# A change to a kernel

A Trainium2 kernel in raw Bass. Each change is traced through the code before it is run; then its result is given, and at the end why.

## The inputs

The reference program's inputs, by name, type and shape:

~~~text
L0_attn_a_hidden_states: float32 [4, 1024, 128]
L0_attn_a_attention_mask: int32 [4, 256]
L0_attn_a_ln_attn_g: float32 [128]
L0_attn_a_ln_attn_b: float32 [128]
L0_attn_a_Wq: float32 [128, 128]
L0_attn_a_bq: float32 [128]
L0_attn_a_Wk: float32 [128, 128]
L0_attn_a_bk: float32 [128]
L0_attn_a_Wv: float32 [128, 128]
L0_attn_a_bv: float32 [128]
L0_attn_a_ln_conv_g: float32 [128]
L0_attn_a_ln_conv_b: float32 [128]
L0_attn_a_conv_w: float32 [128, 32, 4]
L0_attn_a_conv_b: float32 [128]
L0_attn_a_ln_boom_g: float32 [128]
L0_attn_a_ln_boom_b: float32 [128]
L0_attn_a_Wb: float32 [512, 128]
L0_attn_a_bb: float32 [512]
L0_attn_a_Wu: float32 [128, 512]
L0_attn_a_bu: float32 [128]
L0_attn_b_w_in: float32 [384, 128]
L0_attn_b_w_out: float32 [128, 128]
L0_ffn_Wg: float32 [8, 128, 512]
L0_ffn_Wu: float32 [8, 128, 512]
L0_ffn_Wd: float32 [8, 512, 128]
~~~

## The kernel

This version passes the check below. Parts that the changes do not touch are left out, as marked.

~~~python
from contextlib import ExitStack
import concourse.bass as bass
import numpy as np
from concourse import mybir
F32 = mybir.dt.float32
F32R = mybir.dt.float32r
BF16 = mybir.dt.bfloat16
I32 = mybir.dt.int32
BF16_NP = mybir.dt.np(BF16)
ALU = mybir.AluOpType
ACT = mybir.ActivationFunctionType
AX = mybir.AxisListType
P = 128
D = 128
B, S = 4, 1024
TOK = B * S
NT = 512
TILES = TOK // NT
SUB = NT // P
BLK = S // P
# ... lines 21 to 24 left out
CH = EXPERTS * FFN // P
WCOLS = EXPERTS * FFN
HEADS, HD = 16, 8
HG = 4
NG = HEADS // HG
UNITS = B * NG
PARTS = 3
QK_ROWS = PARTS * PARTS * HD
AL_ROWS = 12
K1 = QK_ROWS + AL_ROWS
K2 = K1 + PARTS
MROWS = HG * SUB
SCALE = float(np.float32(1.0) / np.sqrt(np.float32(HD)))
# ... lines 38 to 44 stand in the diff
PAR_ROWS = 15
T_Q, T_K, T_V, T_BOOM, T_DOWN, T_CONV, T_IN, T_OUT = 0, 1, 2, 3, 7, 11, 15, 18
T_COUNT = 19
def build(nc, ap):
    x_in, out = ap["hidden"], ap["out"]
    with ExitStack() as ctx:
        def sb(name, shape, dt=F32, stack=ctx):
            return stack.enter_context(nc.sbuf_tensor(name, shape, dt))
        def sem(name):
            return ctx.enter_context(nc.semaphore(name))
# ... lines 55 to 66 left out
        wout = sb("wout", [P, D])
        half = sb("half", [P, BLK])
        eps = sb("eps", [P, BLK])
        zeros = sb("zeros", [P, BLK])
        zcol = sb("zcol", [P, 1])
        fence = sb("fence", [P, 1])
        st = sb("st", [P, BLK, 6])
        mv = sb("mv", [P, BLK, 2])
        lnw = sb("lnw", [P, 8, BLK])
        ntok = sb("ntok", [P, NT])
        ps = ctx.enter_context(nc.psum_tensor("ps", [P, 8, NT], F32))
        with ExitStack() as pa:
            raw = [sb(f"raw{m}", [P, S], F32, pa) for m in range(3)]
# ... lines 80 to 84 left out
            rinv = sb("rinv", [P, S], F32, pa)
            a0_tok = sb("a0_tok", [P, S], F32, pa)
            hc_tok = sb("hc_tok", [P, S], F32, pa)
            a0T = sb("a0T", [P, S], F32, pa)
            hT = sb("hT", [P, TAPS - 1 + S], F32, pa)
            h2T = sb("h2T", [P, S], F32, pa)
            cq = sb("cq", [P, S], F32, pa)
            pq = sb("pq", [P, S], F32, pa)
# ... lines 93 to 99 left out
        with ExitStack() as pt:
            qs = [sb(f"qs{i}", [K2, HG, S], BF16, pt) for i in range(2)]
            ks = [sb(f"ks{i}", [K2, HG, S], BF16, pt) for i in range(2)]
            vp = sb("vp", [P, 2, BLK, HG, 32], F32, pt)
            v_tok = sb("v_tok", [P, BLK, D], F32, pt)
            pr = sb("pr", [P, 2, HG, NT], F32, pt)
            ctxt = sb("ctxt", [P, BLK, D], F32, pt)
# ... lines 107 to 113 stand in the diff
            v_out = sb("v_out", [P, TILES, NT], F32, pp)
        qkd = [nc.dram_tensor(n, (PARTS, D, TOK), BF16, kind="Internal").ap() for n in ("qd", "kd")]
        vd = nc.dram_tensor("vd", (TOK, D), F32, kind="Internal").ap()
        md = nc.dram_tensor("md", (2, 2, PARTS, MROWS, P), BF16, kind="Internal").ap()
        names = """x_loaded small_loaded zeros pool_setup conv_loaded
            wraw_T wt_ready par_T par_ready rinv_ready
            raw_loaded split_hi split_lo
            a_st a_mv a_pool a_tokd a_toka a_T a_copyD a_hT a_conv a_a1 a_T5 a_st5 a_mv5 a_n5 a_n5d
            a_T7 a_h2 a_qkv a_d8 a_a2 a_T9 a_st9 a_mv9 a_n9 a_n9d a_T10 a_h3 a_up a_gel a_dn a_y a_T13
            a_x1 stored""".split()
        s = {n: sem(n) for n in names}
        FF_NAMES = "st mv rs norm xT xhi xlo gate up silu prod hhi hlo dn y_done y_out yT xadd".split()
# ... lines 126 to 133 stand in the diff
            return ps[:, n, :]
        def xs(blk, n=1):
            return x[:, bass.ds(blk * P + NT, n * P)]
        def col(r):
            return par[:, r:r + 1]
        def W(slot, n=1):
            return wt[:, slot * P:(slot + n) * P]
# ... lines 141 to 162 left out
        def store_qkv(sp):
            with sp.Fori(0, TILES) as t:
                sp.wait_ge(G["third"], t * 2 + 2)
                sp.wait_ge(G["second"], t * 2 + 2)
                sp.wait_ge(G["first"], t * 2 + 2)
                for m in range(2):
                    sp.dma_start(qkd[m].rearrange("i f t -> f i t")[:, :, bass.ds(t * NT, NT)],
                                 qkp[:, bass.ds(t, 1), m, :, :].rearrange("p a i t -> p (a i) t")
                                 ).then_inc(G["stored"], 16)
                sp.wait_ge(G["vcopy"], t + 1)
                sp.dma_start(vd.rearrange("(n p) d -> p n d", p=P)[:, bass.ds(t * SUB, SUB), :],
                             v_out[:, bass.ds(t, 1), :].rearrange("p a (n d) -> p (a n) d", d=D)
# ... lines 175 to 226 stand in the diff
        def _(sp):
            for b in range(B):
                sp.dma_start(x[:, (SUB + b * BLK) * P:(SUB + b * BLK + BLK) * P].rearrange("p (n d) -> p n d", d=D),
                             x_blk[:, b * BLK:(b + 1) * BLK, :]).then_inc(s["x_loaded"], 16)
            with sp.Fori(0, B) as b:
                sp.wait_ge(s["split_lo"], b * 3 + 1)
                for m in range(3):
                    n = 2 if m < 2 else BLK
                    sp.dma_start(raw[m][:, :].rearrange("p (n f) -> p n f", n=n),
                                 ffn_src[m][:, bass.ds(b * n, n), :]).then_inc(s["raw_loaded"], 16)
            sp.wait_ge(s["a_x1"], TILES)
            store_qkv(sp)
            attention_loads(sp)
            sp.wait_ge(T["xadd"], 2 * B)
            sp.wait_ge(FS[1]["xadd"], TILES + 1)
            sp.dma_start(o_blk, x[:, NT:].rearrange("p (n d) -> p n d", d=D)).then_inc(s["stored"], 16)
            sp.wait_ge(s["stored"], 16)
        @block.gpsimd
        def _(pool):
# ... lines 246 to 252 left out
            setup(g.affine_select(out=ident[:], in_=ident[:], compare_op=ALU.not_equal, fill=1.0, base=0,
# ... lines 254 to 256 left out
            for gr in range(GROUPS):
                r = slice(gr * GW, (gr + 1) * GW)
# ... lines 259 to 267 left out
            for mask, sign in ((mask_qk, 1), (mask_kq, -1)):
                setup(g.memset(a0_tok[:, 0:P], 0.0))
                setup(g.affine_select(out=a0_tok[:, 0:P], in_=a0_tok[:, 0:P], compare_op=ALU.is_ge, fill=NEG,
                                      base=0, pattern=[[-sign, P]], channel_multiplier=sign))
                setup(g.tensor_copy(mask[:], a0_tok[:, 0:P]))
            def rstd(base, wait, n_wait, first):
                pool.wait_ge(wait, n_wait)
                done = [0]
                def link(ins):
                    done[0] += 1
                    ins.then_inc(s["a_pool"], 1)
                    pool.wait_ge(s["a_pool"], base + done[0])
# ... lines 280 to 288 left out
                src = 6 if first else 1
# ... lines 290 to 292 left out
            with pool.Fori(0, B) as b:
# ... lines 294 to 298 left out
                for m in range(3):
                    g.tensor_tensor(w_lo[m][:, bass.ds(b * S, S)], raw[m][:],
                                    w_hi[m][:, bass.ds(b * S, S)].bitcast(F32), ALU.subtract).then_inc(s["split_lo"], 1)
# ... lines 302 to 321 left out
        def _(pe):
            def transpose4(dst, src):
                for j in range(SUB):
                    mm = pe.transpose(dst[:, j * P:(j + 1) * P], src[:, j * P:(j + 1) * P], ident[:])
                return mm
            pe.wait_ge(s["pool_setup"], 8)
            pe.wait_ge(s["small_loaded"], 16 * N_SMALL)
            for t in range(T_COUNT):
                src = convx[:, t - T_CONV, :] if T_CONV <= t < T_IN else wraw[:, (t if t < T_CONV else t - 4) * P:(t + 1 if t < T_CONV else t - 3) * P]
                mm = pe.transpose(bank(t // 4)[:, (t % 4) * P:(t % 4 + 1) * P], src, ident[:])
# ... lines 332 to 335 left out
            with pe.Fori(0, B) as b:
# ... lines 337 to 341 left out
                for u in range(2):
                    pe.wait_ge(s["a_hT"], b * 2 + u + 1)
                    for k in range(TAPS):
                        mm = pe.matmul(bank(4 + u), W(T_CONV + k), hT[:, u * NT + k:u * NT + k + NT],
# ... lines 346 to 381 left out
            def ffn(f):
# ... lines 383 to 389 left out
                def down(h, c):
# ... lines 391 to 394 left out
                    mm = pe.matmul(dst, w_lo[2][:, w], h_hi[:, c % 2, :], start=False, stop=(c == CH - 1))
                    mm.then_inc(f["y_done"] if c == CH - 1 else f["dn"], 1)
                def pair(i, last):
                    for h in range(2):
                        t = i * 2 + h
                        end = last and h == 1
                        for c in range(CH):
# ... lines 402 to 414 left out
                            if c == 16 and not end:
                                pe.wait_ge(f["xadd"], t + 1)
                                pe.wait_ge(f["norm"], t * SUB + 2 * SUB)
                                transpose4(bank(7), ntok).then_inc(f["xT"], 1)
                pe.wait_ge(f["norm"], SUB)
                transpose4(bank(7), ntok).then_inc(f["xT"], 1)
# ... lines 421 to 428 left out
                pe.wait_ge(f["xadd"], TILES + 1)
            def project():
                def tile(h, t, last):
                    pe.wait_ge(G["xlo"], t + 1)
                    for m in range(2):
                        w = slice(m * D, (m + 1) * D)
# ... lines 435 to 438 left out
                    w = slice(2 * D, 3 * D)
                    for j in range(SUB):
                        tok = slice(j * P, (j + 1) * P)
                        dst = bank(4 + h)[:, tok]
                        pe.matmul(dst, xn_hi[:, h, tok], win_hi[:, w], start=True, stop=False)
                        pe.matmul(dst, xn_lo[:, h, tok], win_hi[:, w], start=False, stop=False)
                        mm = pe.matmul(dst, xn_hi[:, h, tok], win_lo[:, w], start=False, stop=True)
                    mm.then_inc(G["v"], 1)
                    if not last:
                        pe.wait_ge(G["norm"], t * SUB + 2 * SUB)
                        transpose4(bank(7), ntok).then_inc(G["xT"], 1)
                        pe.wait_ge(G["third"], t * 2 + 2)
                        pe.wait_ge(G["vcopy"], t + 1)
                pe.wait_ge(G["norm"], SUB)
                transpose4(bank(7), ntok).then_inc(G["xT"], 1)
                with pe.Fori(0, TILES // 2 - 1) as i:
                    tile(0, i * 2, False)
                    tile(1, i * 2 + 1, False)
# ... lines 457 to 468 stand in the diff
                        diag = lo + w == keys
                        pe.matmul(ps[:, r + lo // NT, 0:w], lhs, ks[slot][0:K1, h, lo:lo + w],
                                  start=True, stop=not diag)
                    d = i * P % NT
                    pe.matmul(ps[:, r + i * P // NT, d:d + P], identb[:], mask_qk[:], start=False,
                              stop=True).then_inc(T["job"], 1)
                def maxima_T(c, n_red):
                    pe.wait_ge(T["reduced"], n_red)
                    pe.transpose(bank(7)[0:MROWS, 0:P], negm[:, c, :], ident[:]).then_inc(T["mT"], 1)
                def scores(n, slot, st, h):
                    c, j = STEPS[st]
# ... lines 480 to 486 stand in the diff
                                   qs[slot][:, h, q0:q0 + w], start=True, stop=not diag)
                    if diag:
                        mm = pe.matmul(bank(4 + k % 2)[:, 0:P], identb[:], mask_kq[:], start=False, stop=True)
                    mm.then_inc(T["scores"], 1)
                def weigh(n, slot, st):
# ... lines 492 to 499 stand in the diff
                                       stop=(j == SUB * c + SUB - 1))
                    if j == SUB * c + SUB - 1:
                        mm.then_inc(T["pv"], 1)
# ... lines 503 to 564 stand in the diff
            attention()
            ffn(FS[1])
        @block.scalar
        def _(act):
            a = nc.scalar
            load_small(act)
            act.wait_ge(s["wraw_T"], 1)
            for k in range(4):
                w = min(T_IN - 4 * k, 4) * P
                a.copy(wt[:, k * NT:k * NT + w], bank(k)[:, 0:w]).then_inc(s["wt_ready"], 1)
            for dst, src in w_in_blocks(win_hi):
                a.copy(dst, src).then_inc(s["wt_ready"], 1)
            a.copy(wout[:], bank(4)[:, 2 * P:3 * P]).then_inc(s["wt_ready"], 1)
# ... lines 578 to 582 left out
            with act.Fori(0, B) as b:
                act.wait_ge(s["a_pool"], b * PA + 9)
                for j in range(BLK):
                    a.activation(hc_tok[:, j * P:(j + 1) * P], xs(b * BLK + j), ACT.Identity,
# ... lines 587 to 592 left out
                for m in range(3):
                    a.copy(w_hi[m][:, bass.ds(b * S, S)], raw[m][:]).then_inc(s["split_hi"], 1)
# ... lines 595 to 620 left out
            def ffn(f):
                def silu(c):
                    a.activation(sg[:, c % 2, :], bank(c % 2), ACT.Silu).then_inc(f["silu"], 1)
                def split_input(h):
                    a.copy(xn_hi[:, h, :], bank(7)).then_inc(f["xhi"], 1)
                def pair(i, last):
                    for h in range(2):
                        t = i * 2 + h
                        end = last and h == 1
                        for c in range(CH):
# ... lines 631 to 637 left out
                            a.copy(h_hi[:, c % 2, :], hid[:, c % 4, :]).then_inc(f["hhi"], 1)
                            if c == 1:
                                act.wait_ge(f["y_done"], t + 1)
                                a.copy(yS[:], bank(5 - h)).then_inc(f["y_out"], 1)
# ... lines 642 to 652 left out
                a.copy(yS[:], bank(5)).then_inc(f["y_out"], 1)
            def project():
                def tile(h, t, last):
                    for m in range(2):
                        act.wait_ge(G["qk"], t * 2 + m + 1)
                        a.activation(part(t, m, 0), bank(2 * m + h), ACT.Copy,
                                     scale=SCALE if m == 0 else 1.0).then_inc(G["first"], 1)
                    act.wait_ge(G["v"], t + 1)
                    a.copy(v_out[:, bass.ds(t, 1), :].rearrange("p a n -> p (a n)"), bank(4 + h)).then_inc(G["vcopy"], 1)
                    if not last:
                        act.wait_ge(G["xT"], t + 2)
                        a.copy(xn_hi[:, 1 - h, :], bank(7)).then_inc(G["xhi"], 1)
                    for m in range(2):
                        act.wait_ge(G["rest"], t * 2 + m + 1)
                        a.copy(part(t, m, 1), qkr[:, h, m, :]).then_inc(G["second"], 1)
                act.wait_ge(G["xT"], 1)
                a.copy(xn_hi[:, 0, :], bank(7)).then_inc(G["xhi"], 1)
# ... lines 670 to 673 left out
                tile(1, TILES - 1, True)
            def attention():
                def place_values(b, g):
                    act.wait_ge(T["v_loaded"], b * 16 + 16)
                    a.copy(vp[:, g % 2, :, :, 0:HD],
                           v_tok[:, :, g * HG * HD:(g + 1) * HG * HD].rearrange("p j (h d) -> p j h d", h=HG)
# ... lines 680 to 711 stand in the diff
            ffn(FS[1])
        @block.vector
        def _(dve):
            v = nc.vector
            v.memset(zcol[:], 0.0).then_inc(s["zeros"], 1)
            dve.wait_ge(s["zeros"], 1)
# ... lines 718 to 724 left out
            for (dst, src), (hi, _) in zip(w_in_blocks(win_lo), w_in_blocks(win_hi)):
                v.tensor_tensor(dst, src, hi.bitcast(F32), ALU.subtract).then_inc(s["wt_ready"], 1)
            dve.wait_ge(s["x_loaded"], 16 * B)
            dve.wait_ge(s["par_ready"], 1)
            def stats(b, src, st_sem, mv_sem, waits):
                for j in range(BLK):
                    if j in waits:
                        dve.wait_ge(*waits[j])
                    v.bn_stats(st[:, j, :], src(j)).then_inc(st_sem, 1)
                dve.wait_ge(st_sem, b * BLK + BLK)
                v.memset(fence[:], 0.0)
                for j in range(BLK):
                    v.bn_aggr(mv[:, j, :], st[:, j, :]).then_inc(mv_sem, 1)
            with dve.Fori(0, B) as b:
                stats(b, lambda j: xs(b * BLK + j), s["a_st"], s["a_mv"], {})
                dve.wait_ge(s["a_pool"], b * PA + 9)
                for j in range(BLK):
                    v.tensor_scalar(a0_tok[:, j * P:(j + 1) * P], xs(b * BLK + j), mv[:, j, 0:1],
                                    lnw[:, 1, j:j + 1], ALU.subtract, ALU.mult).then_inc(s["a_tokd"], 1)
# ... lines 744 to 746 left out
                for u in range(2):
                    dve.wait_ge(s["a_conv"], b * 2 + u + 1)
                    dve.wait_ge(s["a_copyD"], b * 2 + u + 1)
                    v.scalar_tensor_tensor(a0T[:, u * NT:(u + 1) * NT], bank(4 + u), col(R_CONV_BIAS),
                                           a0T[:, u * NT:(u + 1) * NT], ALU.add, ALU.add).then_inc(s["a_a1"], 1)
# ... lines 752 to 754 left out
                for u in (1,):
                    for j in range(SUB, BLK):
                        v.tensor_scalar(a0_tok[:, j * P:(j + 1) * P], bank(u)[:, (j % 4) * P:(j % 4 + 1) * P],
                                        mv[:, j, 0:1], lnw[:, 1, j:j + 1], ALU.subtract, ALU.mult).then_inc(s["a_n5d"], 1)
                for u in range(2):
# ... lines 760 to 762 left out
                    v.tensor_tensor_scan(cq[:, sl], bank(4 + u), col(R_BQ).to_broadcast([P, NT]),
                                         0.0 if u == 0 else cq[:, NT - 1:NT], ALU.add, ALU.add).then_inc(s["a_d8"], 1)
# ... lines 765 to 771 left out
                    v.tensor_tensor_scan(hc_tok[:, sl], pq[:, sl], zcol[:].to_broadcast([P, NT]),
                                         0.0 if u == 0 else hc_tok[:, NT - 1:NT], ALU.add, ALU.add).then_inc(s["a_d8"], 1)
# ... lines 774 to 779 left out
                    v.tensor_tensor(a0T[:, sl], a0T[:, sl], pq[:, sl], ALU.add).then_inc(s["a_a2"], 1)
# ... lines 781 to 783 left out
                for u in (1,):
                    for j in range(SUB, BLK):
                        v.tensor_scalar(a0_tok[:, j * P:(j + 1) * P], bank(2 + u)[:, (j % 4) * P:(j % 4 + 1) * P],
                                        mv[:, j, 0:1], lnw[:, 1, j:j + 1], ALU.subtract, ALU.mult).then_inc(s["a_n9d"], 1)
# ... lines 788 to 810 left out
            def ffn(f):
# ... lines 812 to 814 left out
                def split_input(h):
                    v.tensor_tensor(xn_lo[:, h, :], bank(7), xn_hi[:, h, :].bitcast(F32),
                                    ALU.subtract).then_inc(f["xlo"], 1)
                def pair(i, last):
                    for h in range(2):
                        t = i * 2 + h
                        end = last and h == 1
                        for c in range(CH):
# ... lines 823 to 828 left out
                            v.tensor_tensor(h_lo[:, c % 2, :], hid[:, c % 4, :], h_hi[:, c % 2, :].bitcast(F32),
                                            ALU.subtract).then_inc(f["hlo"], 1)
                            if c == 5:
                                dve.wait_ge(f["yT"], t + 1)
                                v.tensor_tensor(xs(t * SUB - SUB, SUB), xs(t * SUB - SUB, SUB), bank(7),
                                                ALU.add).then_inc(f["xadd"], 1)
# ... lines 835 to 858 left out
                v.tensor_tensor(xs(TILES * SUB - SUB, SUB), xs(TILES * SUB - SUB, SUB), bank(7),
                                ALU.add).then_inc(f["xadd"], 1)
            def project():
                stats4, norm4 = norm_steps(G)
                def split_input(t, h):
                    dve.wait_ge(G["xhi"], t + 1)
                    v.tensor_tensor(xn_lo[:, h, :], bank(7), xn_hi[:, h, :].bitcast(F32),
                                    ALU.subtract).then_inc(G["xlo"], 1)
                def tile(h, t, last):
                    if not last:
                        stats4(t + 1, t * SUB + SUB)
                    for m in range(2):
                        dve.wait_ge(G["first"], t * 2 + m + 1)
                        v.scalar_tensor_tensor(qkr[:, h, m, :], bank(2 * m + h), SCALE if m == 0 else 1.0,
                                               part(t, m, 0), ALU.mult, ALU.subtract).then_inc(G["rest"], 1)
                    if not last:
# ... lines 875 to 877 left out
                    for m in range(2):
                        dve.wait_ge(G["second"], t * 2 + m + 1)
                        v.tensor_tensor(part(t, m, 2), qkr[:, h, m, :], part(t, m, 1),
                                        ALU.subtract).then_inc(G["third"], 1)
                stats4(0, 0)
                dve.wait_ge(G["rs"], 2)
                norm4(0)
                split_input(0, 0)
                with dve.Fori(0, TILES // 2 - 1) as i:
                    tile(0, i * 2, False)
                    tile(1, i * 2 + 1, False)
# ... lines 889 to 912 stand in the diff
                    dve.wait_ge(T["oT"], n * 2 + c + 1)
                    v.reciprocal(rl[:], src[:, :, :, HD]).then_inc(T["onorm"], 1)
                    dve.wait_ge(T["onorm"], n * 2 + c + 1)
                    v.tensor_tensor(
                        ctxt[:, c * SUB:(c + 1) * SUB, g * HG * HD:(g + 1) * HG * HD].rearrange(
# ... lines 918 to 950 stand in the diff
            attention()
            ffn(FS[1])
LOADS = 16 * (PARTS + PARTS * PARTS + 2)
PA = 9 + 4 + 4
NAMES = {"hidden": "attn_a_hidden_states", "conv_w": "attn_a_conv_w", "conv_b": "attn_a_conv_b",
         "ln_conv_g": "attn_a_ln_conv_g", "ln_conv_b": "attn_a_ln_conv_b",
# ... lines 957 to 962 left out
def bf16_parts(a, n):
    parts, rest = [], np.asarray(a, np.float64)
    for _ in range(n):
# ... lines 966 to 969 left out
def alibi_rows():
    slope = (2.0 ** (-8.0 / HEADS * (np.arange(HEADS, dtype=np.float32) + 1.0))).astype(np.float32)
    pos = np.arange(S)
    cut = [(pos // P * P).astype(BF16_NP), (pos % P).astype(BF16_NP)]
    k_rows = np.ones((AL_ROWS + PARTS, HEADS, S), BF16_NP)
    q_rows = np.zeros((AL_ROWS, HEADS, S), BF16_NP)
    r = 0
    for c in cut:
        for p in bf16_parts(slope, PARTS):
            k_rows[r], q_rows[r] = c[None, :], p[:, None]
            k_rows[r + 1], q_rows[r + 1] = -p[:, None], c[None, :]
# ... lines 981 to 996 left out
~~~

## The check

Each version is built for the chip and then run in the instruction-level simulator with its race detector on. The run must end, and the outputs must be finite and agree with the reference within bounds. A version can fail by a data race, a semaphore race, a deadlock, NaN or inf, wrong values, a read of memory that it has not written, or a refusal by the build. The simulator fills memory that was never written with NaN and refuses most reads of bytes that still belong to an earlier tile. The race detector takes semaphore waits and drains, with what follows from them, as order. Queue order serves between TensorE's matmuls and transposes, except in the row-tile case below; on another engine it does not order a compute instruction's write after an earlier compute instruction's read, whatever the distance. It also counts as data races, when nothing orders them, two engines on one PSUM bank and 32-partition quadrant, reads included; two matmuls from different row tiles of one tiling mode into one bank and quadrant; and two Pool instructions in which different Q7 cores both read or both write the same 16 partitions, the cores being counted from each operand's start partition. A wait on an engine's compute instruction covers its earlier compute instructions. Most reads of SBUF or PSUM bytes last written under another tensor's name are refused, padding included.

## Change 1, to the kernel above

~~~diff
--- before.py
+++ after.py
@@ -38,7 +38,8 @@
 STEPS = [(c, j) for c in range(2) for j in range(SUB * c + SUB)]
 NST = len(STEPS) * HG
 JOBS = [(h, i) for c in range(2) for h in range(HG) for i in range(SUB * c, SUB * c + SUB)]
-JOBS_AFTER = [0, 0, 0, 0, 4, 6, 6, 4, 3, 3, 3, 3]
+JOBS_AFTER = [4, 4, 4, 4, 3, 3, 2, 2, 2, 2, 2, 0]
+HEADS_FIRST = HG // 2
 NEG = -1e30
 (R_CONV_G, R_CONV_B, R_CONV_BIAS, R_ATTN_G, R_ATTN_B, R_BQ, R_BK, R_BV, R_BOOM_G, R_BOOM_B, R_BB,
  R_BU) = (0, 1, 2, 3, 4, 5, 6, 7, 8, 9, 10, 14)
@@ -107,7 +108,8 @@
             rl = sb("rl", [P, SUB, HG], F32, pt)
             negm = sb("negm", [P, 2, MROWS], F32, pt)
             mpart = sb("mpart", [MROWS, PARTS, P], BF16, pt)
-            mres = sb("mres", [MROWS, 2, P], F32, pt)
+            mres = sb("mres", [MROWS, P], F32, pt)
+            ctxT = sb("ctxT", [P, NT], F32, pt)
         with ExitStack() as pp:
             qkp = sb("qkp", [P, TILES, 2, PARTS, NT], BF16, pp)
             qkr = sb("qkr", [P, 2, 2, NT], F32, pp)
@@ -126,8 +128,8 @@
         FS = [{n: sem(f"ff{layer}_{n}") for n in FF_NAMES} for layer in range(2)]
         PREP_NAMES = "st mv rs norm xT xhi xlo qk v first rest second third vcopy stored".split()
         G = {n: sem(f"prep_{n}") for n in PREP_NAMES}
-        ATT_NAMES = """init v_loaded loaded0 loaded1 vp scores exp pv o_out oT onorm ctx job reduced mT m_split
-            m_parts m_stored m_loaded cT c_out proj xadd""".split()
+        ATT_NAMES = """init v_loaded loaded00 loaded01 loaded10 loaded11 m_loaded0 m_loaded1 vp scores exp pv o_out oT onorm ctx job reduced mT m_split
+            m_parts m_stored cT c_out proj xadd""".split()
         T = {n: sem(f"att_{n}") for n in ATT_NAMES}
         block = ctx.enter_context(nc.Block())
         def bank(n):
@@ -175,52 +177,54 @@
                              ).then_inc(G["stored"], 16)
             sp.wait_ge(G["stored"], 16 * 3 * TILES)
         def attention_loads(sp):
-            def load_unit(b, g):
-                hs, tok, slot = slice(g * HG, (g + 1) * HG), bass.ds(b * S, S), g % 2
-                got = T[f"loaded{slot}"]
+            def load_half(b, g, c):
+                hs, slot = slice(g * HG, (g + 1) * HG), g % 2
+                tok, at = bass.ds(b * S + c * NT, NT), slice(c * NT, (c + 1) * NT)
+                got = T[f"loaded{slot}{c}"]
                 q_rows = qkd[0].rearrange("i (d h) t -> i d h t", h=HEADS)
                 k_rows = qkd[1].rearrange("j (d h) t -> (j d) h t", h=HEADS)
                 for i in range(PARTS):
                     r = i * PARTS * HD
-                    sp.dma_start(ks[slot][r:r + PARTS * HD], k_rows[:, hs, tok]).then_inc(got, 16)
+                    sp.dma_start(ks[slot][r:r + PARTS * HD, :, at], k_rows[:, hs, tok]).then_inc(got, 16)
                     for j in range(PARTS):
-                        sp.dma_start(qs[slot][r + j * HD:r + (j + 1) * HD], q_rows[i, :, hs, tok]).then_inc(got, 16)
-                sp.dma_start(qs[slot][QK_ROWS:K1], ap["al_q"][:, hs, :]).then_inc(got, 16)
-                sp.dma_start(ks[slot][QK_ROWS:K2], ap["al_k"][:, hs, :]).then_inc(got, 16)
+                        sp.dma_start(qs[slot][r + j * HD:r + (j + 1) * HD, :, at],
+                                     q_rows[i, :, hs, tok]).then_inc(got, 16)
+                sp.dma_start(qs[slot][QK_ROWS:K1, :, at], ap["al_q"][:, hs, at]).then_inc(got, 16)
+                sp.dma_start(ks[slot][QK_ROWS:K2, :, at], ap["al_k"][:, hs, at]).then_inc(got, 16)
             def load_v(b):
                 sp.dma_start(v_tok[:], vd.rearrange("(n p) d -> p n d", p=P)[:, bass.ds(b * BLK, BLK), :]
                              ).then_inc(T["v_loaded"], 16)
-            def load_max(e, slot, c):
-                sp.wait_ge(T["m_parts"], e * 3 + 3)
-                sp.dma_start(md[slot, c].rearrange("i r q -> r i q"), mpart[:]).then_inc(T["m_stored"], 16)
-                sp.wait_ge(T["m_stored"], e * 16 + 16)
-                sp.dma_start(qs[slot][K1:K2, :, c * NT:(c + 1) * NT],
-                             md[slot, c].rearrange("i (h n) q -> i h (n q)", h=HG)).then_inc(T["m_loaded"], 16)
-            load_unit(0, 0)
+            def unit(b, g, first=False, last=False):
+                n = b * NG + g
+                if not (last and g == NG - 1):
+                    if not first:
+                        sp.wait_ge(T["scores"], n * NST)
+                    load_half(b + (g + 1) // NG, (g + 1) % NG, 1)
+                if g == NG - 2 and not last:
+                    sp.wait_ge(T["vp"], n + 2)
+                    load_v(b + 1)
+                if not (last and g >= NG - 2):
+                    sp.wait_ge(T["scores"], n * NST + 2 * SUB * HG)
+                    load_half(b + (g + 2) // NG, (g + 2) % NG, 0)
+            load_half(0, 0, 0)
+            load_half(0, 0, 1)
             load_v(0)
-            load_unit(0, 1)
-            load_max(0, 0, 0)
-            def batch(b, last):
-                for g in range(NG):
-                    n = b * NG + g
-                    load_max(n * 2 + 1, g % 2, 1)
-                    if g == NG - 2 and not last:
-                        sp.wait_ge(T["vp"], n + 2)
-                        load_v(b + 1)
-                    if not (last and g == NG - 1):
-                        load_max(n * 2 + 2, (g + 1) % 2, 0)
-                    if not (last and g >= NG - 2):
-                        sp.wait_ge(T["scores"], n * NST + NST)
-                        load_unit(b + (g + 2) // NG, (g + 2) % NG)
+            load_half(0, 1, 0)
+            unit(0, 0, first=True)
             with sp.Fori(0, B - 1) as b:
-                batch(b, False)
-            batch(B - 1, True)
+                for g in range(1, NG):
+                    unit(b, g)
+                unit(b + 1, 0)
+            for g in range(1, NG):
+                unit(B - 1, g, last=True)
         def w_in_blocks(dst):
             for m, src in enumerate((bank(3)[:, 3 * P:4 * P], bank(4)[:, 0:P], bank(4)[:, P:2 * P])):
                 to = dst[:, m * D:(m + 1) * D]
                 if m < 2:
                     to, src = to.rearrange("p (d h) -> p h d", h=HEADS), src.rearrange("p (h d) -> p h d", h=HEADS)
                 yield to, src
+        def job_bank(k):
+            return k % 4 if k < MROWS else 2 * (k % 2)
         def part(t, m, i):
             return qkp[:, bass.ds(t, 1), m, i, :].rearrange("p a n -> p (a n)")
         @block.sync
@@ -457,12 +461,13 @@
                 tile(0, TILES - 2, False)
                 tile(1, TILES - 1, True)
             def attention():
-                def take_max(k, n_done, slot):
+                def take_max(k, base, slot):
                     h, i = JOBS[k]
-                    r = 2 * (k % 2)
                     keys = (i + 1) * P
-                    if not (isinstance(n_done, int) and n_done + k < 2):
-                        pe.wait_ge(T["reduced"], n_done + (k - 1))
+                    free = k // 2 - 1 if k < 4 else k - 3 if k < MROWS else MROWS - 2 if k == MROWS else k - 1
+                    if not (isinstance(base, int) and base + free < 1):
+                        pe.wait_ge(T["reduced"], base + free)
+                    r = job_bank(k)
                     lhs = qs[slot][0:K1, h, i * P:(i + 1) * P]
                     for lo in range(0, keys, NT):
                         w = min(NT, keys - lo)
@@ -480,7 +485,7 @@
                     k = st * HG + h
                     q0 = max(c * NT, j * P)
                     w = (c + 1) * NT - q0
-                    if k >= 2:
+                    if not (isinstance(n, int) and n == 0 and k < 2):
                         pe.wait_ge(T["exp"], n * NST + (k - 1))
                     diag = j >= c * SUB
                     mm = pe.matmul(bank(4 + k % 2)[:, 0:w], ks[slot][:, h, j * P:(j + 1) * P],
@@ -492,8 +497,8 @@
                     c, j = STEPS[st]
                     q0 = max(c * NT, j * P) - c * NT
                     pe.wait_ge(T["exp"], n * NST + (st * HG + HG))
-                    if c == 1 and j == 0:
-                        pe.wait_ge(T["o_out"], n * 2 + 1)
+                    if j == 0 and not (isinstance(n, int) and n * 2 + c == 0):
+                        pe.wait_ge(T["o_out"], n * 2 + c)
                     for h in range(HG):
                         mm = pe.matmul(ps[32 * h:32 * h + 32, 6, q0:NT], vp[:, slot, j, h, :],
                                        pr[:, st % 2, h, 0:NT - q0], start=(j == 0),
@@ -503,62 +508,91 @@
                 def result_T(n, c):
                     pe.wait_ge(T["o_out"], n * 2 + c + 1)
                     transpose4(bank(7), ntok).then_inc(T["oT"], 1)
-                def project_out(b):
-                    for u in range(2):
-                        transpose4(bank(7), ctxt[:, u * SUB:(u + 1) * SUB, :].rearrange("p j d -> p (j d)")
-                                   ).then_inc(T["cT"], 1)
-                        pe.wait_ge(T["c_out"], b * 2 + u + 1)
-                        if u == 1:
-                            pe.wait_ge(T["xadd"], b * 2 + 1)
-                        for j in range(SUB):
-                            mm = pe.matmul(bank(6)[:, j * P:(j + 1) * P], ntok[:, j * P:(j + 1) * P],
-                                           wout[:], start=True, stop=True)
-                        mm.then_inc(T["proj"], 1)
-                    pe.wait_ge(T["xadd"], b * 2 + 2)
-                pe.wait_ge(T["loaded0"], LOADS)
+                def context_T(b, u):
+                    pe.wait_ge(T["ctx"], b * (2 * NG) + 2 * NG)
+                    if u == 1:
+                        pe.wait_ge(T["xadd"], b * 2 + 1)
+                    transpose4(bank(7), ctxt[:, u * SUB:(u + 1) * SUB, :].rearrange("p j d -> p (j d)")
+                               ).then_inc(T["cT"], 1)
+                def project_out(b, u):
+                    pe.wait_ge(T["c_out"], b * 2 + u + 1)
+                    for j in range(SUB):
+                        mm = pe.matmul(bank(7)[:, j * P:(j + 1) * P], ctxT[:, j * P:(j + 1) * P],
+                                       wout[:], start=True, stop=True)
+                    mm.then_inc(T["proj"], 1)
+                def unit(b, g, first=False, last=False):
+                    n = b * NG + g
+                    slot = g % 2
+                    more = not (last and g == NG - 1)
+                    base = n * len(JOBS) + len(JOBS)
+                    k = 0
+                    for st in range(len(STEPS)):
+                        if STEPS[st][1] == 0:
+                            pe.wait_ge(T[f"m_loaded{STEPS[st][0]}"], n * 16 + 16)
+                        n_jobs = JOBS_AFTER[st] if more else 0
+                        for h in range(HG):
+                            if h == HEADS_FIRST:
+                                if st == 1:
+                                    pe.wait_ge(T["vp"], n + 1)
+                                if st >= 1:
+                                    weigh(n, slot, st - 1)
+                                elif not first:
+                                    weigh(n - 1, 1 - slot, len(STEPS) - 1)
+                            scores(n, slot, st, h)
+                            for _ in range((h + 1) * n_jobs // HG - h * n_jobs // HG):
+                                if k % MROWS == 0:
+                                    pe.wait_ge(T[f"loaded{1 - slot}{k // MROWS}"],
+                                               b * (2 * LOADS) + ((g + 1) // 2 + 1) * LOADS)
+                                take_max(k, base, 1 - slot)
+                                k += 1
+                        if st == 1 and not first:
+                            pe.wait_ge(T["m_split"], n * 2 + 2)
+                            result_T(n - 1, 1)
+                        if g == 0 and not first:
+                            if st in (2, 4):
+                                context_T(b - 1, st // 2 - 1)
+                            if st in (3, 5):
+                                project_out(b - 1, st // 2 - 1)
+                        if st == 6 and more:
+                            if first:
+                                pe.wait_ge(T["m_split"], 2)
+                            elif g == 0:
+                                pe.wait_ge(T["xadd"], b * 2)
+                            else:
+                                pe.wait_ge(T["ctx"], n * 2)
+                            maxima_T(0, base + MROWS)
+                        if st == 7:
+                            if more:
+                                pe.wait_ge(T["m_split"], n * 2 + 3)
+                            else:
+                                pe.wait_ge(T["ctx"], n * 2)
+                            result_T(n, 0)
+                        if st == len(STEPS) - 1 and more:
+                            pe.wait_ge(T["ctx"], n * 2 + 1)
+                            maxima_T(1, base + len(JOBS))
+                pe.wait_ge(T["loaded00"], LOADS)
                 for k in range(len(JOBS)):
+                    if k == MROWS:
+                        pe.wait_ge(T["loaded01"], LOADS)
                     take_max(k, 0, 0)
-                maxima_T(0, MROWS)
-                def batch(b, last):
-                    for g in range(NG):
-                        n = b * NG + g
-                        slot = g % 2
-                        k = 0
-                        pe.wait_ge(T["m_loaded"], n * 32 + 16)
-                        pe.wait_ge(T["vp"], n + 1)
-                        for st in range(len(STEPS)):
-                            if STEPS[st] == (1, 0):
-                                pe.wait_ge(T["m_loaded"], n * 32 + 32)
-                            n_jobs = 0 if last and g == NG - 1 else JOBS_AFTER[st]
-                            for h in range(HG):
-                                scores(n, slot, st, h)
-                                for _ in range((n_jobs + HG - 1 - h) // HG):
-                                    if k == 0:
-                                        pe.wait_ge(T[f"loaded{1 - slot}"],
-                                                   b * (2 * LOADS) + ((g + 1) // 2 + 1) * LOADS)
-                                    take_max(k, n * len(JOBS) + len(JOBS), 1 - slot)
-                                    k += 1
-                            if st == 0:
-                                maxima_T(1, n * len(JOBS) + len(JOBS))
-                            if st >= 1:
-                                weigh(n, slot, st - 1)
-                            if st == 6:
-                                pe.wait_ge(T["m_split"], n * 2 + 2)
-                                result_T(n, 0)
-                            if st == 9 and not (last and g == NG - 1):
-                                pe.wait_ge(T["ctx"], n * 2 + 1)
-                                maxima_T(0, n * len(JOBS) + (len(JOBS) + MROWS))
-                        weigh(n, slot, len(STEPS) - 1)
-                        if last and g == NG - 1:
-                            pe.wait_ge(T["ctx"], n * 2 + 1)
-                        else:
-                            pe.wait_ge(T["m_split"], n * 2 + 3)
-                        result_T(n, 1)
-                        pe.wait_ge(T["ctx"], n * 2 + 2)
-                    project_out(b)
+                    if k == MROWS + 1:
+                        maxima_T(0, MROWS)
+                pe.wait_ge(T["m_split"], 1)
+                maxima_T(1, len(JOBS))
+                unit(0, 0, first=True)
                 with pe.Fori(0, B - 1) as b:
-                    batch(b, False)
-                batch(B - 1, True)
+                    for g in range(1, NG):
+                        unit(b, g)
+                    unit(b + 1, 0)
+                for g in range(1, NG):
+                    unit(B - 1, g, last=True)
+                weigh(UNITS - 1, 1, len(STEPS) - 1)
+                pe.wait_ge(T["ctx"], UNITS * 2 - 1)
+                result_T(UNITS - 1, 1)
+                for u in range(2):
+                    context_T(B - 1, u)
+                    project_out(B - 1, u)
+                pe.wait_ge(T["xadd"], B * 2)
             ffn(FS[0])
             project()
             pe.wait_ge(G["stored"], 16 * 3 * TILES)
@@ -680,32 +714,62 @@
                            ).then_inc(T["vp"], 1)
                 def result_out(n, c):
                     act.wait_ge(T["pv"], n * 2 + c + 1)
-                    if c == 1:
-                        act.wait_ge(T["oT"], n * 2 + 1)
+                    if not (isinstance(n, int) and n * 2 + c == 0):
+                        act.wait_ge(T["oT"], n * 2 + c)
                     a.copy(ntok[:], bank(6)).then_inc(T["o_out"], 1)
-                def batch(b, last):
-                    for g in range(NG):
-                        n = b * NG + g
-                        for st, (c, j) in enumerate(STEPS):
-                            w = (c + 1) * NT - max(c * NT, j * P)
-                            for h in range(HG):
-                                k = st * HG + h
-                                act.wait_ge(T["scores"], n * NST + (k + 1))
-                                a.activation(pr[:, st % 2, h, 0:w], bank(4 + k % 2)[:, 0:w],
-                                             ACT.Exp).then_inc(T["exp"], 1)
-                            if st == SUB:
-                                result_out(n, 0)
-                                if not (last and g == NG - 1):
-                                    place_values(b + (g + 1) // NG, (g + 1) % NG)
-                        result_out(n, 1)
-                    for u in range(2):
-                        act.wait_ge(T["cT"], b * 2 + u + 1)
-                        a.copy(ntok[:], bank(7)).then_inc(T["c_out"], 1)
+                def context_out(b, u):
+                    act.wait_ge(T["cT"], b * 2 + u + 1)
+                    if u == 1:
+                        act.wait_ge(T["proj"], b * 2 + 1)
+                    a.copy(ctxT[:], bank(7)).then_inc(T["c_out"], 1)
+                def maxima_out(e, slot, c):
+                    act.wait_ge(T["m_parts"], e * 3 + 3)
+                    act.dma_start(md[slot, c].rearrange("i r q -> r i q"), mpart[:]).then_inc(T["m_stored"], 16)
+                def maxima_in(e, slot, c):
+                    act.wait_ge(T["m_stored"], e * 16 + 16)
+                    act.dma_start(qs[slot][K1:K2, :, c * NT:(c + 1) * NT],
+                                  md[slot, c].rearrange("i (h n) q -> i h (n q)", h=HG)
+                                  ).then_inc(T[f"m_loaded{c}"], 16)
+                def unit(b, g, first=False, last=False):
+                    n = b * NG + g
+                    more = not (last and g == NG - 1)
+                    for st, (c, j) in enumerate(STEPS):
+                        w = (c + 1) * NT - max(c * NT, j * P)
+                        for h in range(HG):
+                            k = st * HG + h
+                            act.wait_ge(T["scores"], n * NST + (k + 1))
+                            a.activation(pr[:, st % 2, h, 0:w], bank(4 + k % 2)[:, 0:w],
+                                         ACT.Exp).then_inc(T["exp"], 1)
+                        if st == 0 and not first:
+                            result_out(n - 1, 1)
+                            maxima_out(n * 2 + 1, g % 2, 1)
+                        if st == 1 and not first:
+                            maxima_in(n * 2 + 1, g % 2, 1)
+                        if st == 8 and more:
+                            maxima_out(n * 2 + 2, 1 - g % 2, 0)
+                        if st == 9 and more:
+                            maxima_in(n * 2 + 2, 1 - g % 2, 0)
+                        if st == 1 and more:
+                            place_values(b + (g + 1) // NG, (g + 1) % NG)
+                        if g == 0 and not first and st in (2, 4):
+                            context_out(b - 1, st // 2 - 1)
+                        if st == SUB:
+                            result_out(n, 0)
+                for c in range(2):
+                    maxima_out(c, 0, c)
+                    maxima_in(c, 0, c)
                 act.wait_ge(T["init"], 2)
                 place_values(0, 0)
+                unit(0, 0, first=True)
                 with act.Fori(0, B - 1) as b:
-                    batch(b, False)
-                batch(B - 1, True)
+                    for g in range(1, NG):
+                        unit(b, g)
+                    unit(b + 1, 0)
+                for g in range(1, NG):
+                    unit(B - 1, g, last=True)
+                result_out(UNITS - 1, 1)
+                for u in range(2):
+                    context_out(B - 1, u)
             ffn(FS[0])
             project()
             attention()
@@ -889,24 +953,26 @@
                 tile(0, TILES - 2, False)
                 tile(1, TILES - 1, True)
             def attention():
-                def reduce_job(k, n_done):
+                def reduce_job(k, base):
                     h, i = JOBS[k]
-                    r = 2 * (k % 2)
                     c, col_ = divmod(k, MROWS)
-                    dve.wait_ge(T["job"], n_done + (k + 1))
+                    dve.wait_ge(T["job"], base + (k + 1))
                     v.tensor_reduce(negm[:, c, col_:col_ + 1],
-                                    ps[:, r:r + 2, :].rearrange("p a n -> p (a n)")[:, 0:(i + 1) * P],
+                                    ps[:, job_bank(k):job_bank(k) + 1 + i // SUB, :].rearrange(
+                                        "p a n -> p (a n)")[:, 0:(i + 1) * P],
                                     AX.X, ALU.max, negate=True).then_inc(T["reduced"], 1)
-                def split_max(e, c):
+                def split_max(e):
                     src = bank(7)[0:MROWS, 0:P]
+                    if not (isinstance(e, int) and e == 0):
+                        dve.wait_ge(T["m_stored"], e * 16)
                     dve.wait_ge(T["mT"], e + 1)
                     v.tensor_copy(mpart[:, 0, :], src).then_inc(T["m_parts"], 1)
                     dve.wait_ge(T["m_parts"], e * 3 + 1)
-                    v.tensor_tensor(mres[:, 0, :], src, mpart[:, 0, :], ALU.subtract).then_inc(T["m_split"], 1)
+                    v.tensor_tensor(mres[:], src, mpart[:, 0, :], ALU.subtract).then_inc(T["m_split"], 1)
                     dve.wait_ge(T["m_split"], e + 1)
-                    v.tensor_copy(mpart[:, 1, :], mres[:, 0, :]).then_inc(T["m_parts"], 1)
+                    v.tensor_copy(mpart[:, 1, :], mres[:]).then_inc(T["m_parts"], 1)
                     dve.wait_ge(T["m_parts"], e * 3 + 2)
-                    v.tensor_tensor(mpart[:, 2, :], mres[:, 0, :], mpart[:, 1, :],
+                    v.tensor_tensor(mpart[:, 2, :], mres[:], mpart[:, 1, :],
                                     ALU.subtract).then_inc(T["m_parts"], 1)
                 def normalise(n, g, c):
                     src = bank(7).rearrange("p (t h w) -> p t h w", t=SUB, h=HG)
@@ -918,33 +984,43 @@
                             "p t (h d) -> p t h d", h=HG),
                         src[:, :, :, 0:HD], rl[:].unsqueeze(3).to_broadcast([P, SUB, HG, HD]),
                         ALU.mult).then_inc(T["ctx"], 1)
+                def add_projection(b, u):
+                    dve.wait_ge(T["proj"], b * 2 + u + 1)
+                    v.tensor_tensor(xs(b * BLK + u * SUB, SUB), xs(b * BLK + u * SUB, SUB), bank(7),
+                                    ALU.add).then_inc(T["xadd"], 1)
+                def unit(b, g, first=False, last=False):
+                    n = b * NG + g
+                    more = not (last and g == NG - 1)
+                    k = 0
+                    for st in range(len(STEPS)):
+                        if st == 0 and not first:
+                            split_max(n * 2 + 1)
+                        if st == 2 and not first:
+                            normalise(n - 1, (g - 1) % NG, 1)
+                        if g == 0 and not first and st in (4, 6):
+                            add_projection(b - 1, st // 2 - 2)
+                        if st == 7 and more:
+                            split_max(n * 2 + 2)
+                        if st == 8:
+                            normalise(n, g, 0)
+                        for _ in range(JOBS_AFTER[st] if more else 0):
+                            reduce_job(k, n * len(JOBS) + len(JOBS))
+                            k += 1
                 for k in range(len(JOBS)):
                     reduce_job(k, 0)
-                split_max(0, 0)
-                def batch(b, last):
-                    for g in range(NG):
-                        n = b * NG + g
-                        more = not (last and g == NG - 1)
-                        k = 0
-                        dve.wait_ge(T["m_stored"], n * 32 + 16)
-                        split_max(n * 2 + 1, 1)
-                        for st in range(len(STEPS)):
-                            for _ in range(JOBS_AFTER[st] if more else 0):
-                                reduce_job(k, n * len(JOBS) + len(JOBS))
-                                k += 1
-                            if st == 6:
-                                normalise(n, g, 0)
-                            if st == 9 and more:
-                                dve.wait_ge(T["m_stored"], n * 32 + 32)
-                                split_max(n * 2 + 2, 0)
-                        normalise(n, g, 1)
-                    for u in range(2):
-                        dve.wait_ge(T["proj"], b * 2 + u + 1)
-                        v.tensor_tensor(xs(b * BLK + u * SUB, SUB), xs(b * BLK + u * SUB, SUB), bank(6),
-                                        ALU.add).then_inc(T["xadd"], 1)
+                    if k == MROWS + 1:
+                        split_max(0)
+                split_max(1)
+                unit(0, 0, first=True)
                 with dve.Fori(0, B - 1) as b:
-                    batch(b, False)
-                batch(B - 1, True)
+                    for g in range(1, NG):
+                        unit(b, g)
+                    unit(b + 1, 0)
+                for g in range(1, NG):
+                    unit(B - 1, g, last=True)
+                normalise(UNITS - 1, NG - 1, 1)
+                for u in range(2):
+                    add_projection(B - 1, u)
             dve.wait_ge(s["a_x1"], TILES)
             ffn(FS[0])
             project()
~~~

### Trace

1. The hunks in order.
 - Constants: `JOBS_AFTER` becomes `[4,4,4,4,3,3,2,2,2,2,2,0]`; `HEADS_FIRST = 2` is new.
 - SBUF: `mres` loses a plane; `ctxT` is new.
 - Semaphores: `loaded{slot}{c}` and `m_loaded{c}` replace the coarser ones.
 - SP: loads go by half unit; the maxima DMAs leave this queue.
 - `job_bank`: jobs below 16 use one bank each of 0..3.
 - PE: new `take_max` waits, `weigh` placed inside the heads loop and one step later across units, bank 7 shared by maxima, results, context and projection.
 - ACT: issues the maxima DMAs, delays `result_out(n-1,1)`, copies context to `ctxT`.
 - DVE: `split_max`, `normalise`, `add_projection` and jobs reordered; projection read from bank 7.

2. Counts and space. STEPS has 4+8=12 entries, NST=48, JOBS 32, MROWS 16. `JOBS_AFTER` sums to 16 by step 3 and to 32 by step 10. In PE, `(h + 1) * n_jobs // HG - h * n_jobs // HG` telescopes to n_jobs. Net growth in `pt` is 2048-512 bytes, while `qkp` and `v_out` alone make the alternative stack `pp` 64 KiB; the growth is small. Three more semaphores is also small.

3. Do `take_max` waits free the right banks? For k=0,1 the wait is base-1: job 30 of the previous unit held banks 0,1 and is the 31st reduction, so base-1 is exact. For k=2,3 it is base, covering job 31 in banks 2,3. For k=4..15, k-3 covers job k-4. At k=16 the target is banks 0,1, last used by jobs 12,13, and 14 is waited for. At k=17 the wait is 16, covering 14 and 15. Later, k-1 covers k-2. The first unit skips only k=0..3. Jobs below 16 have i at most 3, so keys fit one bank, and `job_bank(k) + 1 + i // SUB` reads one bank there and two afterwards. Closed.

4. `negm`. Jobs 0..15 rewrite plane 0 after DVE's earlier `split_max(2n)` (step 7 of unit n-1), which waited `mT` for the transpose that read it. Plane 1 is rewritten from step 4; `split_max(2n+1)` came at step 0. Closed by `dve.wait_ge(T["mT"], e + 1)`.

5. Bank 7, middle unit n with g=0. Entering, it holds maxima 2n+1. Step 1 waits `m_split` 2n+2, which follows both DVE reads, then `result_T(n-1,1)` makes `oT` 2n. DVE step 2 normalises, `ctx` 2n=8b. Step 2 `context_T(b-1,0)` waits ctx `(b-1)*8+8`=8b. ACT copies, `c_out`; step 3 projects into bank 7; DVE step 4 adds, `xadd` 2b-1. Step 4 waits exactly that. Step 5 projects, DVE step 6 adds, `xadd` 2b. Step 6 waits `b * 2` before maxima 2n+2. Step 7 waits `m_split` 2n+3 before `result_T(n,0)`; step 11 waits ctx 2n+1 before the next maxima. With g nonzero, step 6 waits ctx 2n. Unit 0 waits `m_split` 2; the last unit waits ctx 2n=30, then 31. No bank conflict remains.

6. Prologue. Does `split_max(0)` fall outside its loop in DVE? Its `if` is indented as `reduce_job(k, 0)`, so it follows job 17. PE issues `maxima_T(0, MROWS)` after k=17 too, so k=18 cannot hold it up. `maxima_T(1, 32)` waits `m_split` 1. DVE's `split_max(1)` waits `m_stored` 16, supplied by ACT's `maxima_out(0, 0, 0)`. No cycle.

7. `mpart`, `mres`, `rl` on DVE, where queue order does not cover a write after a read. `split_max(e)` first waits `m_stored` e*16; that DMA followed `m_parts` (e-1)*3+3, the increment of the instruction that last read `mres`. So both are ordered. `rl` for (n,0) follows `oT`, before which PE waited ctx 2n (directly, or through `context_T` when g=0); for (n,1), ctx 2n+1 was waited at step 11, or explicitly at the end. Closed.

8. Scores, exp and `pr`. Score k waits exp n*48+k-1, the release of the bank used two earlier; 48 is even so parity carries across units. ACT's exp at (st,h) overwrites `pr[st%2]`, read by weigh(st-2). That weigh is issued in step st-1 before head 2, ahead of every score of st; the Trainium skill's tensor engine page says matmuls complete in program order, so the `scores` wait covers it. weigh(n-1,11) in step 0 precedes step 1's rewrite of plane 1.

9. Bank 6, `ntok`, `vp`. j=0 waits `o_out` 2n+c, covering the prior evacuation. `result_out` waits `oT` 2n+c, so the preceding `ntok` transpose is done. weigh(n,4) in step 5 needs o_out 2n+1, from ACT step 4, whose pv comes from weigh(n,3) in PE step 4: no circle. ACT writes the other `vp` slot at step 1, after that step's scores, hence after weigh(n-1,11). v_tok reload waits vp n+2, the batch's fourth placement.

10. Half loads. Each half has 3+9+2=14 DMAs, so LOADS=224 still fits. For unit n+1 PE waits `b*448 + ((g+1)//2+1)*224`; with g=3 that is the third load of slot 0 counted from batch b, correct. Half 1 of n+1 overwrites unit n-1's after scores n*48. Half 0 of n+2 overwrites unit n's after n*48+32: eight steps, through (1,3); steps 8..11 read keys from 512 up and queries from 512 up. Is any job still reading the slot? Unit n's jobs ran in unit n-1. First trip: halves (0,0,0),(0,0,1),(0,1,0), then (0,1,1) with no wait into a fresh slot. Closed. A following load on one semaphore starts only after PE passed the preceding wait.

11. Maxima DMAs on ACT. ACT is a legal HWDGE issuer; the Trainium skill's DMA page requires the first DMA's full semaphore before a dependent one, and `act.wait_ge(T["m_stored"], e * 16 + 16)` supplies it. `md[slot,c]` is rewritten two units later, after PE waited `m_loaded{c}` and ACT waited later scores. Rows K1:K2 are outside `take_max`'s 0:K1, and their prior score readers belong to an earlier unit.

12. Deadlock sweep at g=0. ACT stalls after step 2 for `cT`, needing ctx from DVE step 2, needing `oT` from PE step 1, needing ACT step 0: acyclic. DVE step 4 waits proj from PE step 3; jobs 12..15 there need reduced at most base+12, already done. ACT step 4 waits cT 2b, needing xadd 2b-1 from DVE step 4. DVE step 7 needs mT from PE step 6, which needs reduced base+16 and xadd 2b, both earlier. ACT step 8 needs m_parts from DVE step 7. All edges point backwards.

13. `ctxT` is written by ACT before `c_out`, then read by PE, under its own name; rewrites follow `cT` or `proj`. `ctxt` for the next batch is first written at step 8, after proj. Tail: ctx 32, context and projection twice, xadd 8, matching SP's `2 * B`. The FFN's own first lines are left out, but DVE's last add waits proj and PE waits xadd before entering.

14. No fault found. The riskiest new access is the half 0 reload while unit n still scores; `sp.wait_ge(T["scores"], n * NST + 2 * SUB * HG)` closes it. Residual risk lies in the left-out buffer layout. The forecast is a pass.

Verdict before the run: it passes the check (chance of passing: 87 in 100).

### Result

The version passed the check.

## Why change 1 passed

A near version failed with a data race:

~~~text
PsumBankConflict: PSUM bank conflict (core 0): PE WRITE(ps) and the earlier DVE READ(ps) both use PSUM bank 7, partitions 0-31, and nothing orders them: the earlier instruction is DVE instruction #1848 and engine PE is only synchronized with DVE instructions through #1846.
Prior Instruction I-13978 : DVE TensorTensor wait:S[att_onorm]>=30 out=[dt.float32@ctxt_set+576:[[1024, 128], [128, 4], [1, 32]]] in=[dt.float32@ps_set+3584:[[4096, 128], [32, 16], [1, 8]], dt.float32@rl_set:[[16, 128], [1, 16], [0, 8]]] op=AluOpType.mult  update:S[att_ctx]++1
[cut]
~~~

From that version to this one:

~~~diff
--- before.py
+++ after.py
@@ -563,5 +563,8 @@
                             maxima_T(0, base + MROWS)
                         if st == 7:
-                            pe.wait_ge(T["m_split"], n * 2 + (3 if more else 2))
+                            if more:
+                                pe.wait_ge(T["m_split"], n * 2 + 3)
+                            else:
+                                pe.wait_ge(T["ctx"], n * 2)
                             result_T(n, 0)
                         if st == len(STEPS) - 1 and more:
~~~

Bank 7 is handed between PE and DVE several times per unit, and ACT reads it too around the units with g = 0; the near version broke it in the last unit, n = 15. Other units pass step 6 through `maxima_T(0, base + MROWS)`, and `n * 2 + 3` then covers `split_max(n * 2 + 2)`. DVE issues that at step 7, after any `normalise(n - 1, (g - 1) % NG, 1)` at step 2. The last unit has no such maxima, so `pe.wait_ge(T["ctx"], n * 2)`, here 30, must guard `result_T(n, 0)`.

The near version waited there for `m_split` 32. That count comes from `split_max(31)` at DVE step 0, before the normalise of step 2.

Its message names the omitted reader: a TensorTensor with `att_onorm>=30` that updates `att_ctx`. With `n * 2 + c + 1` = 30, that is unit 14, c = 1, whose increment brings `ctx` to 30. PE was synchronized only through #1846, and the reader is #1848. The PE writer is not named in full; it is likely a transpose of `result_T(15, 0)`.

The deciding rule, from the check and the message, is that two engines on one bank and quadrant need an order. The PSUM page also calls such a collision a hardware error. The near version on a chip: not run.

The trace in hindsight. The forecast was right. Step 5 decided it: "the last unit waits ctx 2n=30, then 31" is the guard that the near version lacked. Step 7 relies on that wait too, for `rl`. Step 14 named the half 0 reload as the riskiest access, while the near run broke at bank 7 in the last unit. Steps 13 and 14 leave the opening of the FFN and the buffer layout to left-out lines. The pass settles both doubts for this build and simulator, and also the small growth in space and semaphores of step 2.

To carry over. When several uses share one PSUM bank and a later wait stands in for earlier readers, check the first and last trips where the instruction behind that wait is skipped, and find which count there covers the bank's last reader.
